# A change to a kernel

A Trainium2 kernel in raw Bass. Each change is traced through the code before it is run; then its result is given, and at the end why.

## The inputs

The reference program's inputs, by name, type and shape:

~~~text
x: float32 [16, 256, 256]
ctx_768: float32 [16, 256, 192]
L0_xattn_Wq: float32 [256, 256]
L0_xattn_Wk: float32 [192, 256]
L0_xattn_Wv: float32 [192, 256]
L0_xattn_Wo: float32 [256, 256]
L0_xattn_bo: float32 [256]
L0_ffn_w_gate: int32 [768, 256]
L0_ffn_w_up: int32 [768, 256]
L0_ffn_w_down: int32 [256, 768]
~~~

## The kernel

This version passes the check below. Parts that the changes do not touch are left out, as marked.

~~~python
import concourse.bass as bass
from concourse import mybir
from contextlib import ExitStack
F32 = mybir.dt.float32
F16 = mybir.dt.float16
I32 = mybir.dt.int32
ALU = mybir.AluOpType
ACT = mybir.ActivationFunctionType
AXX = mybir.AxisListType.X
B, N, D = 16, 256, 256
C = 192
H, HD = 16, 16
FF = 768
P = 128
PAIRS = H // 2
GROUPS = H // 4
U = 512
NU = B * N // U
UT = U // P
TILES = B * N // P
DK = D // P
REST = C - P
CTX_TERMS = 5
assert 2 * REST == P
FT = FF // P
EPS = 1e-5
WS = 16.0
# ... lines 28 to 34 left out
def early(u):
    return isinstance(u, int) and u < 2
def block_program(nc, x, ctx_t, wq, wk, wv, wo, bo, wg, wu, wd, out):
    stack = ExitStack()
    with stack:
        def sb(name, shape, dt, where=stack):
            return where.enter_context(nc.sbuf_tensor(name, shape, dt))
        def sem(name, where=stack):
            return where.enter_context(nc.semaphore(name))
# ... lines 44 to 48 left out
        wo_h = sb("wo_h", [P, DK, D], F16)
        wo_l = sb("wo_l", [P, DK, D], F16)
        q_dram = nc.dram_tensor("q_split", (B, 2, 2, P, N), F16, kind="Internal").ap()
        k_dram = nc.dram_tensor("k_split", (B, 2, 2, P, N), F16, kind="Internal").ap()
        shapes = ([P, DK, FF], [P, DK, FF], [P, FT, D])
# ... lines 54 to 64 left out
        xt_h = [sb(f"xt_h{i}", [P, DK, U], F16) for i in range(2)]
        xt_l = [sb(f"xt_l{i}", [P, DK, U], F16) for i in range(2)]
        norm_buffers = (stats, mean_var, rstd, var_eps, xn, xt_h, xt_l)
        late = sb("late", [P, 3 * FT * U], F16)
        w_split = [late[:, DK * D * i:DK * D * (i + 1)].rearrange("p (k n) -> p k n", k=DK) for i in range(6)]
        rest = late[:, 6 * DK * D:]
        ctx_odd = [rest[:, DK * U * i:DK * U * (i + 1)].rearrange("p (k t) -> p k t", k=DK) for i in range(2)]
        qk_odd = [rest[:, DK * U * (i + 2):DK * U * (i + 3)].rearrange("p (b e t) -> p b e t", b=2, e=2)
# ... lines 73 to 76 left out
        project(nc, x, ctx_t, wq, wk, wv, wo, bo, x1, ident, half, eps, bo_bc, wo_h, wo_l, q_dram, k_dram,
# ... lines 78 to 82 left out
def ctx_terms(w_h, w_l, c_h, c_l):
    return [(w_h, c_h, 0, P), (w_l, c_h, 0, P), (w_h, c_l, 0, P), (w_h, c_h, 1, P), (w_h, c_l, 1, REST)]
# ... lines 85 to 95 left out
def project(nc, x, ctx_t, wq, wk, wv, wo, bo, x1, ident, half, eps, bo_bc, wo_h, wo_l, q_dram, k_dram,
            v_all, q_stack, k_stack, v_pad, norm_buffers, w_split, ctx_odd, qk_odd, q_stored, k_stored, qk_loaded):
    stack = ExitStack()
    with stack:
        def sb(name, shape, dt):
            return stack.enter_context(nc.sbuf_tensor(name, shape, dt))
        def sem(name):
            return stack.enter_context(nc.semaphore(name))
        w_raw = [sb(f"w_raw{i}", [P, DK, D], F32) for i in range(4)]
        wq_h, wq_l, wk_h, wk_l, wv_h, wv_l = w_split
        ctx_raw = [sb(f"ctx_raw{i}", [P, DK, U], F32) for i in range(2)]
        ctx_h = [sb("ctx_h0", [P, DK, U], F16)[:], ctx_odd[0]]
        ctx_l = [sb("ctx_l0", [P, DK, U], F16)[:], ctx_odd[1]]
        stats, mean_var, rstd, var_eps, xn, xt_h, xt_l = norm_buffers
        q_h, q_l, k_h, k_l = ([sb(f"{n}0", [P, 2, 2, N], F16)[:], odd]
                              for n, odd in zip(("q_h", "q_l", "k_h", "k_l"), qk_odd))
        ps_x = stack.enter_context(nc.psum_tensor("ps_x", [P, DK, U], F32))
        ps_q = stack.enter_context(nc.psum_tensor("ps_q", [P, 2, U], F32))
# ... lines 114 to 120 stand in the diff
        consts_ready = sem("consts_ready")
        ident_zero = sem("ident_zero")
        w_hi, w_lo = sem("w_hi"), sem("w_lo")
        stats_done, mv_done, var_done, rstd_done, xn_done = (sem(n) for n in (
            "stats_done", "mv_done", "var_done", "rstd_done", "xn_done"))
        first_ctx_hi, first_ctx_lo, ctx_split = sem("first_ctx_hi"), sem("first_ctx_lo"), sem("ctx_split")
        k_zeroed = sem("k_zeroed")
        xt_ready, xt_hi, xt_lo = sem("xt_ready"), sem("xt_hi"), sem("xt_lo")
        q_ready, q_hi, q_lo = sem("q_ready"), sem("q_hi"), sem("q_lo")
        k_ready, k_hi, k_lo = sem("k_ready"), sem("k_hi"), sem("k_lo")
        v_ready, v_copied = sem("v_ready"), sem("v_copied")
        def walk(eng, step):
            for u in range(2):
                step(u, u, 0, lambda d: u + d >= 0)
# ... lines 135 to 141 left out
        def _(sp):
            def load_unit(u, s):
                sp.dma_start(x1[:, bass.ds(UT * u, UT), :],
                             x[bass.ds(U * u, U), :].rearrange("(t p) d -> p t d", p=P)).then_inc(x_loaded[s], 16)
            def load_ctx(u, s):
                src = ctx_t[:, bass.ds(U * u, U)]
                sp.dma_start(ctx_raw[s][:, 0, :], src[0:P]).then_inc(ctx_loaded[s], 16)
                sp.dma_start(ctx_raw[s][0:REST, 1, :], src[P:C]).then_inc(ctx_loaded[s], 16)
                sp.dma_start(ctx_raw[s][REST:P, 1, :], src[P:C]).then_inc(ctx_loaded[s], 16)
            def store_unit(u, s):
                sp.wait_ge(k_hi, u + 1)
                sp.dma_start(k_dram[bass.ds(2 * u, 2), :, 0].rearrange("b e p t -> p (b e) t"),
                             k_h[s].rearrange("p b e t -> p (b e) t")).then_inc(k_stored[s], 16)
                sp.wait_ge(k_lo, 2 * u + 2)
                sp.dma_start(k_dram[bass.ds(2 * u, 2), :, 1].rearrange("b e p t -> p (b e) t"),
                             k_l[s].rearrange("p b e t -> p (b e) t")).then_inc(k_stored[s], 16)
                sp.wait_ge(q_hi, u + 1)
                sp.dma_start(q_dram[bass.ds(2 * u, 2), :, 0].rearrange("b e p t -> p (b e) t"),
                             q_h[s].rearrange("p b e t -> p (b e) t")).then_inc(q_stored[s], 16)
# ... lines 161 to 174 stand in the diff
            sp.dma_start(w_raw[1][:], wo.rearrange("(k p) n -> p k n", p=P)).then_inc(w_loaded[3], 16)
            sp.dma_start(bo_bc[:], bo.partition_broadcast(P)).then_inc(bo_loaded, 16)
            def step(u, s, turn, has):
                if has(2):
                    if isinstance(u, int) and u == 0:
                        sp.wait_ge(first_ctx_lo, 2)
                    else:
                        sp.wait_ge(ctx_split, 4 * u)
                    load_ctx(u + 2, s)
                if not has(2):
                    sp.wait_ge(k_stored[0], 32)
                    sp.wait_ge(q_stored[0], 32)
                    sp.wait_ge(q_zeroed, 1)
                    load_qk(sp, 0, 0, q_dram, k_dram, q_stack, k_stack, qk_loaded)
                store_unit(u, s)
            walk(sp, step)
            sp.wait_ge(bo_loaded, 16)
        @block.gpsimd
        def _(pool):
# ... lines 194 to 203 left out
            def rstd_unit(u, s):
                pool.wait_ge(mv_done, u + 1)
                if not (isinstance(u, int) and u == 0):
                    pool.wait_ge(rstd_done, u)
                nc.gpsimd.tensor_tensor(var_eps[:], mean_var[s][:, :, 1], eps[:], ALU.add).then_inc(var_done, 1)
                pool.wait_ge(var_done, u + 1)
                nc.gpsimd.tensor_tensor(rstd[s][:], var_eps[:], half[:], ALU.pow).then_inc(rstd_done, 1)
            def split_ctx(u, s):
                for k, rows in ((0, P), (1, REST)):
                    nc.gpsimd.tensor_copy(ctx_h[s][:, k, :], ctx_raw[s][:, k, :]).then_inc(ctx_split, 1)
                    pool.wait_ge(ctx_split, 4 * (u - 1) + 2 * k + 1)
                    nc.gpsimd.tensor_tensor(ctx_l[s][0:rows, k, :], ctx_raw[s][0:rows, k, :],
                                            ctx_h[s][0:rows, k, :], ALU.subtract).then_inc(ctx_split, 1)
            rstd_unit(0, 0)
            pool.wait_ge(ctx_loaded[1], 48)
            split_ctx(1, 1)
# ... lines 220 to 226 stand in the diff
                if not has(-2):
                    for r in range(2 * u, 2 * u + 2):
                        nc.gpsimd.memset(q_stack[r][:].rearrange("p a t -> p (a t)").bitcast(I32), 0).then_inc(q_zeroed, 1)
            walk(pool, step)
        @block.vector
        def _(dve):
            def stats_unit(u, s, turn):
                dve.wait_ge(x_loaded[s], 16 * (turn + 1))
                if not early(u):
                    dve.wait_ge(mv_done, u - 1)
                    dve.wait_ge(xn_done, u - 1)
                    dve.wait_ge(rstd_done, u - 1)
                for t in range(UT):
                    last = nc.vector.bn_stats(stats[s][:, t, :], x1[:, bass.ds(UT * u + t, 1), :].rearrange("p a d -> p (a d)"))
# ... lines 241 to 245 left out
            def normalise_unit(u, s):
                dve.wait_ge(rstd_done, u + 1)
                if not early(u):
                    dve.wait_ge(xt_ready, u - 1)
# ... lines 250 to 254 left out
            def low(dst, ps, hi, scale, done):
                nc.vector.scalar_tensor_tensor(out=dst, in0=ps, scalar=scale, in1=hi,
                                               op0=ALU.mult, op1=ALU.subtract).then_inc(done, 1)
            def xt_low(u, s):
                dve.wait_ge(xt_hi, u + 1)
                low(xt_l[s][:], ps_x[:], xt_h[s][:], 1.0, xt_lo)
            def k_low(u, s, turn):
# ... lines 262 to 264 left out
                for e in range(2):
                    low(k_l[s][:, :, e], ps_k[:, e].rearrange("p (b t) -> p b t", b=2), k_h[s][:, :, e], 1.0 / WS, k_lo)
            def q_low(u, s, turn):
                dve.wait_ge(q_hi, u + 1)
                if not early(u):
                    dve.wait_ge(q_stored[s], 32 * turn)
                for e in range(2):
                    low(q_l[s][:, :, e], ps_q[:, e].rearrange("p (b t) -> p b t", b=2), q_h[s][:, :, e], SC / WS, q_lo)
            def weight_low(n):
                raw, hi, lo = ((w_raw[2], wk_h, wk_l), (w_raw[3], wv_h, wv_l), (w_raw[0], wq_h, wq_l), (w_raw[1], wo_h, wo_l))[n]
                dve.wait_ge(w_hi, 2 * n + 2)
                low(lo[:, 0, :], raw[:, 0, :], hi[:, 0, :], WS, w_lo)
                if n < 2:
                    low(hi[REST:P, 1, :], raw[REST:P, 1, :], hi[REST:P, 1, :], WS, w_lo)
                else:
                    low(lo[:, 1, :], raw[:, 1, :], hi[:, 1, :], WS, w_lo)
            for k, rows in ((0, P), (1, REST)):
# ... lines 282 to 288 stand in the diff
            weight_low(1)
            weight_low(2)
            normalise_unit(0, 0)
            stats_unit(1, 1, 0)
            dve.wait_ge(stats_done, 2)
            aggregate_unit(1, 1)
            def first_step():
                k_low(0, 0, 0)
                xt_low(0, 0)
                stats_unit(2, 0, 1)
                dve.wait_ge(stats_done, 3)
                normalise_unit(1, 1)
                aggregate_unit(2, 0)
                q_low(0, 0, 0)
                xt_low(1, 1)
                weight_low(3)
# ... lines 305 to 321 left out
        def _(act):
            def xt_high(u, s):
                act.wait_ge(xt_ready, u + 1)
                if not early(u):
                    act.wait_ge(q_ready, u - 1)
                nc.scalar.activation(xt_h[s][:], ps_x[:], ACT.Copy).then_inc(xt_hi, 1)
            def k_high(u, s, turn):
                act.wait_ge(k_ready, u + 1)
                if not early(u):
                    act.wait_ge(k_stored[s], 32 * turn)
                nc.scalar.activation(k_h[s].rearrange("p b e t -> p e b t"),
                                     ps_k[:].rearrange("p e (b t) -> p e b t", b=2), ACT.Copy, scale=1.0 / WS).then_inc(k_hi, 1)
            def q_high(u, s, turn):
                act.wait_ge(q_ready, u + 1)
                if not early(u):
                    act.wait_ge(q_stored[s], 32 * turn)
                nc.scalar.activation(q_h[s].rearrange("p b e t -> p e b t"),
                                     ps_q[:].rearrange("p e (b t) -> p e b t", b=2), ACT.Copy, scale=SC / WS).then_inc(q_hi, 1)
            def v_copy(u):
                act.wait_ge(v_ready, u + 1)
                nc.scalar.activation(v_all[:, bass.ds(UT * u, UT), :].rearrange("p t n -> p (t n)"),
# ... lines 343 to 349 stand in the diff
                nc.scalar.activation(k_stack[r][:].rearrange("p a e t -> p (a e t)").bitcast(F32),
# ... lines 351 to 361 stand in the diff
                    act.dma_start(x1[:, bass.ds(UT * (u + 2), UT), :],
                                  x[bass.ds(U * (u + 2), U), :].rearrange("(t p) d -> p t d", p=P)).then_inc(x_loaded[s], 16)
                k_high(u, s, turn)
                if not has(-1):
                    xt_high(0, 0)
                    v_copy(0)
                q_high(u, s, turn)
                if has(1):
                    xt_high(u + 1, 1 - s)
                if has(-1):
                    v_copy(u)
                else:
                    weight_high(3)
                if not has(-2):
                    for r in ((1,), (2, 3))[u]:
# ... lines 377 to 379 left out
        def _(pe):
            def transpose_x(u, s, first):
                pe.wait_ge(xn_done, u + 1)
                if not first:
                    pe.wait_ge(xt_lo, u)
                for k in range(DK):
                    for t in range(UT):
                        last = nc.tensor.transpose(ps_x[:, k, P * t:P * (t + 1)], xn[s][:, t, P * k:P * (k + 1)], ident[:])
                last.then_inc(xt_ready, 1)
            def project_q(u, s, first):
                pe.wait_ge(xt_lo, u + 1)
                if not first:
                    pe.wait_ge(q_lo, 2 * u)
                for e in range(2):
                    cols = slice(P * e, P * (e + 1))
                    for n, (w, v) in enumerate(((wq_h, xt_h), (wq_l, xt_h), (wq_h, xt_l))):
                        for k in range(DK):
                            last = nc.tensor.matmul(ps_q[:, e, :], w[:, k, cols], v[s][:, k, :],
                                                    start=(n + k == 0), stop=(n == 2 and k == DK - 1))
# ... lines 399 to 412 stand in the diff
            def project_v(u, s, first):
                if not first:
                    pe.wait_ge(v_copied, u)
                for t in range(UT):
                    for n, (w, v, k, rows) in enumerate(ctx_terms(wv_h, wv_l, ctx_h[s], ctx_l[s])):
                        last = nc.tensor.matmul(ps_v[:, t // 2, D * (t % 2):D * (t % 2 + 1)],
                                                v[0:rows, k, P * t:P * (t + 1)], w[0:rows, k, :],
                                                start=(n == 0), stop=(n == CTX_TERMS - 1))
                last.then_inc(v_ready, 1)
            def step(u, s, turn, has):
                project_k(u, s, not has(-1))
                if not has(-1):
                    pe.wait_ge(consts_ready, 3)
                    transpose_x(0, 0, True)
                    pe.wait_ge(w_lo, 4)
                    project_v(0, 0, True)
                    pe.wait_ge(w_lo, 6)
# ... lines 430 to 435 left out
def attend_and_feed(nc, x1, ident, bo_bc, wo_h, wo_l, q_dram, k_dram, v_all, q_stack, k_stack, v_pad,
# ... lines 437 to 439 left out
    with stack:
        def sb(name, shape, dt):
            return stack.enter_context(nc.sbuf_tensor(name, shape, dt))
        def sem(name):
            return stack.enter_context(nc.semaphore(name))
# ... lines 445 to 451 left out
        ot_h = sb("ot_h", [P, DK, N], F16)
        ot_l = sb("ot_l", [P, DK, N], F16)
        ps_s = [stack.enter_context(nc.psum_tensor(f"ps_s{i}", [P, 2, 2, N], F32)) for i in range(2)]
        ps_ms = stack.enter_context(nc.psum_tensor("ps_ms", [P, 2, 2, N], F32))
# ... lines 456 to 460 left out
        w_loaded = [sem(f"w_loaded{n}") for n in range(2)]
# ... lines 462 to 464 left out
        max_cleared, v_padded, bo_added = sem("max_cleared"), sem("v_padded"), sem("bo_added")
# ... lines 466 to 474 left out
        def walk_batches(eng, start, step):
# ... lines 476 to 480 left out
            for i in range(start + LOOPS * RING, B):
                step(i, i, lambda d: (i + d) // RING, lambda d: i + d < B)
        wq_h, wq_l, wk_h, wk_l, wv_h, wv_l = w_split
# ... lines 484 to 488 left out
        stats, mean_var, rstd, var_eps, xn, xt_h, xt_l = norm_buffers
        last_xt_h, last_xt_l = xt_h[1], xt_l[1]
# ... lines 491 to 493 left out
        assert (B - 4) % RING == 0
        w32 = [k_stack[n][:].rearrange("p a e t -> p (a e t)").bitcast(F32)[:, 0:DK * FF]
               .rearrange("p (k n) -> p k n", n=w16[n].shape[2]) for n in range(3)]
        silu = [sb(f"feed_silu{i}", [P, U], F32) for i in range(2)]
        assert 2 * FT * U + 2 * DK * U <= TILES * D
        v_flat = v_all[:].rearrange("p t n -> p (t n)")
        hid_f = [v_flat[:, FT * U * i:FT * U * (i + 1)].rearrange("p (f t) -> p f t", f=FT) for i in range(2)]
        xt_f = [v_flat[:, 2 * FT * U + DK * U * i:2 * FT * U + DK * U * (i + 1)].rearrange("p (k t) -> p k t", k=DK)
                for i in range(2)]
        hid_h = [late[:, FT * U * i:FT * U * (i + 1)].rearrange("p (f t) -> p f t", f=FT) for i in range(2)]
        hid_l = [late[:, 2 * FT * U:].rearrange("p (f t) -> p f t", f=FT),
                 probs[1][:].rearrange("p a e k q -> p (a e k q)")[:, 0:FT * U // 2].bitcast(F16)
                 .rearrange("p (f t) -> p f t", f=FT)]
        ps_x = ps_ms[:].rearrange("p e h k -> p e (h k)")
# ... lines 508 to 512 left out
        xt_ready, xt_full, xt_hi, xt_lo = sem("feed_xt_ready"), sem("feed_xt_full"), sem("feed_xt_hi"), sem("feed_xt_lo")
        gu_ready, silu_done, hid_done, hid_hi, hid_lo = (sem("feed_" + n) for n in (
            "gu_ready", "silu_done", "hid_done", "hid_hi", "hid_lo"))
# ... lines 516 to 527 left out
        def _(sp):
# ... lines 529 to 531 left out
            def load_w_chunk(c):
# ... lines 533 to 535 left out
                sp.dma_start(w_chunk(c), w.rearrange("(k p) n -> p k n", p=P)[:, parts * (c % 2):parts * (c % 2 + 1)]).then_inc(w_loaded[c % 2], 16)
            def step(i, r, turn, has):
# ... lines 538 to 545 left out
                if not has(3):
                    n = i - (B - 3)
# ... lines 548 to 560 left out
            last = bass.ds(B - 2, 2)
# ... lines 562 to 581 left out
            for r in range(RING):
                sp.wait_ge(qk_loaded[r], 16 * QK_DMAS * B // RING)
                sp.wait_ge(max_loaded[r], 16 * B // RING)
            def unit_step(u, s, has):
                if has(1):
                    sp.wait_ge(y_done, u + 1)
                    sp.dma_start(out[bass.ds(U * u, U), :].rearrange("(t p) d -> p t d", p=P),
                                 x1[:, bass.ds(UT * u, UT), :]).then_inc(stored[s], 16)
                else:
                    for h in range(2):
                        sp.wait_ge(y_done, NU + h)
                        rows = bass.ds(U * u + U // 2 * h, U // 2)
# ... lines 594 to 599 left out
        def _(pool):
            def pad_v(b, r):
                nc.gpsimd.tensor_copy(v_pad[r][:, :, :, 0:HD],
                                      v_all[:, bass.ds(2 * b, 2), :].rearrange("p t (h d) -> p t h d", h=H)).then_inc(v_padded, 1)
# ... lines 604 to 626 left out
            for c in range(6):
                parts = w16[c // 2].shape[1] // 2
                pool.wait_ge(w_loaded[c % 2], 16 * (c // 2 + 1))
# ... lines 630 to 651 left out
        def _(dve):
# ... lines 653 to 673 left out
            def residual_attn(b):
# ... lines 675 to 677 left out
                nc.vector.scalar_tensor_tensor(out=tiles, in0=ps_c, scalar=1.0 / WS, in1=tiles,
                                               op0=ALU.mult, op1=ALU.add).then_inc(res_done, 1)
            def step(i, r, turn, has):
                for p in range(PAIRS):
# ... lines 682 to 696 left out
                        if p == 4:
                            ot_low(i - 1)
                        if p == 7:
                            residual_attn(i - 1)
                    if not has(1):
                        if p == 0:
                            stats_unit(0, 0, True)
                        if p == 1:
                            dve.wait_ge(stats_done, 1)
                            aggregate_unit(0, 0)
                        if p == 3:
                            normalise_unit(0, 0, True)
                        if p == 5:
                            stats_unit(1, 1, True)
                        if p == 6:
                            dve.wait_ge(stats_done, 2)
                            aggregate_unit(1, 1)
                        if p == 7:
                            xt_low(0, 0)
            def stats_unit(u, s, first):
                if not first:
                    dve.wait_ge(mv_done, u - 1)
                    dve.wait_ge(xn_done, u - 1)
                    dve.wait_ge(rstd_done, u - 1)
                for t in range(UT):
                    last = nc.vector.bn_stats(stats[s][:, t, :], x1[:, bass.ds(UT * u + t, 1), :].rearrange("p a d -> p (a d)"))
                last.then_inc(stats_done, 1)
            def aggregate_unit(u, s):
                for t in range(UT):
                    last = nc.vector.bn_aggr(mean_var[s][:, t, :], stats[s][:, t, :])
                last.then_inc(mv_done, 1)
            def normalise_unit(u, s, first):
                dve.wait_ge(rstd_done, u + 1)
                if not first:
                    dve.wait_ge(xt_ready, u - 1)
# ... lines 732 to 736 left out
            def xt_low(u, s):
                dve.wait_ge(xt_hi, u + 1)
                nc.vector.tensor_tensor(xt_l[s][:], ps_x, xt_h[s][:], ALU.subtract).then_inc(xt_lo, 1)
            def hidden(u, s, f, first):
                dve.wait_ge(silu_done, FT * u + f + 1)
                if f == 0 and first:
                    dve.wait_ge(v_padded, B)
                if f == 0 and not first:
                    dve.wait_ge(y_ready, u - 1)
                    dve.wait_ge(hid_hi, FT * (u - 1))
                nc.vector.scalar_tensor_tensor(out=hid_f[s][:, f, :], in0=ps_u[f % 2], scalar=W_SCALE * HS,
                                               in1=silu[f % 2][:], op0=ALU.mult, op1=ALU.mult).then_inc(hid_done, 1)
            def hidden_low(u, s, f):
                dve.wait_ge(hid_hi, FT * u + f + 1)
                nc.vector.tensor_tensor(hid_l[s][:, f, :], hid_f[s][:, f, :], hid_h[s][:, f, :],
                                        ALU.subtract).then_inc(hid_lo, 1)
            def residual_ff(u):
                dve.wait_ge(y_ready, u + 1)
                tiles = x1[:, bass.ds(UT * u, UT), :].rearrange("p t d -> p (t d)")
                nc.vector.scalar_tensor_tensor(out=tiles, in0=ps_y.rearrange("p t d -> p (t d)"),
                                               scalar=W_SCALE / HS, in1=tiles,
# ... lines 758 to 763 stand in the diff
                            normalise(B - 1, f - 1)
                        if f == 4:
                            ot_low(B - 1)
                        if f == 5:
# ... lines 768 to 774 stand in the diff
                            xt_low(u + 1, 1 - s)
                        if has(2) and has(-1):
                            stats_unit(u + 2, s, False)
                            dve.wait_ge(stats_done, u + 3)
                        if has(-1):
                            residual_ff(u - 1)
                        if has(2) and has(-1):
                            aggregate_unit(u + 2, s)
                if not has(-1):
                    stats_unit(u + 2, s, False)
                hidden_low(u, s, FT - 1)
                if not has(-1):
                    dve.wait_ge(stats_done, u + 3)
                    aggregate_unit(u + 2, s)
            def last_low(e, ps, hi, lo, scale, high, low):
                dve.wait_ge(high, e + 1)
                nc.vector.scalar_tensor_tensor(out=lo[:, :, e], in0=ps[:, e], scalar=scale,
                                               in1=hi[:, :, e], op0=ALU.mult, op1=ALU.subtract).then_inc(low, 1)
            nc.vector.tensor_copy(diag[:], ident[0:2, 0:2].unsqueeze(2).to_broadcast([2, 2, N])).then_inc(diag_made, 1)
            dve.wait_ge(max_cleared, 2)
            for n in range(PAIRS + 4):
                reduce_pair(n // PAIRS, n // PAIRS, n % PAIRS, True)
                if n in (1, 3):
                    last_low((n - 1) // 2, ps_s[0], last_k_h, last_k_l, 1.0 / WS, last_k_hi, last_k_lo)
                if n in (5, 7):
                    last_low((n - 5) // 2, ps_s[1], last_q_h, last_q_l, SC / WS, last_q_hi, last_q_lo)
# ... lines 801 to 809 left out
        def _(act):
# ... lines 811 to 817 left out
            def copy_pv(b, g, first):
# ... lines 819 to 821 left out
                nc.scalar.activation(o_t[:, g, :], ps_o[:, 0:N], ACT.Copy).then_inc(pv_copied, 1)
            def ot_high(b, first):
# ... lines 824 to 826 left out
                nc.scalar.activation(ot_h[:].rearrange("p k t -> p (k t)"), ps_c, ACT.Copy).then_inc(ot_hi, 1)
            def copy_max(b, r, turn):
                act.wait_ge(max_transposed, b + 1)
                if turn is not None:
                    act.wait_ge(max_loaded[(r + 2) % RING], 16 * turn)
                nc.scalar.activation(max_t[r % 2][:], ps_o[0:2 * H, N:N + P], ACT.Copy).then_inc(max_copied, 1)
            def step(i, r, turn, has):
                for p in range(PAIRS):
                    if p == 0 and has(-1):
                        copy_pv(i - 1, 3, False)
                    if has(0):
                        if p in (2, 4, 6):
                            copy_pv(i, p // 2 - 1, not has(-1))
                        exp_pair(i, p, not has(-1))
                    if p == 3 and has(-1):
                        ot_high(i - 1, not has(-2))
# ... lines 843 to 857 stand in the diff
                    act.wait_ge(hid_done, FT * u + f - 1)
                nc.scalar.activation(silu[f % 2][:], ps_g[f % 2], ACT.Silu, scale=W_SCALE).then_inc(silu_done, 1)
            def hidden_high(u, s, f, first):
                act.wait_ge(hid_done, FT * u + f + 1)
                if f == 0 and not first:
                    act.wait_ge(y_ready, u - 1)
                    act.wait_ge(hid_lo, FT * (u - 1))
# ... lines 865 to 879 stand in the diff
                nc.scalar.activation(hi[:, :, e], ps[:, e], ACT.Copy, scale=scale).then_inc(high, 1)
            act.wait_ge(k_stored[1], 32 * (NU // 2 - 1))
            act.wait_ge(q_stored[1], 32 * (NU // 2 - 1))
            last_high(0, ps_s[0], last_k_h, 1.0 / WS, last_k_ready, last_k_hi)
            last_high(1, ps_s[0], last_k_h, 1.0 / WS, last_k_ready, last_k_hi)
            last_high(0, ps_s[1], last_q_h, SC / WS, last_q_ready, last_q_hi)
            last_high(1, ps_s[1], last_q_h, SC / WS, last_q_ready, last_q_hi)
            copy_max(0, 0, None)
            for h in range(2):
                act.wait_ge(last_v_ready, 2 * h + 2)
# ... lines 890 to 895 stand in the diff
            def score_for_max(b, r, turn, p, first, halves=(0, 1)):
                if p == 0 and 0 in halves:
                    pe.wait_ge(qk_loaded[r], 16 * QK_DMAS * (turn + 1))
                for h in halves:
                    if not (first and p == 0):
                        pe.wait_ge(half_reduced, H * b + 2 * p + h - 1)
                    nc.tensor.matmul(ps_m[h].rearrange("q e k -> q (e k)"), q_stack[r][0:ROW_MAX, p, P * h:P * (h + 1)],
                                     k_stack[r][0:ROW_MAX, p, :, :].rearrange("r e k -> r (e k)"),
                                     start=True, stop=True).then_inc(half_scored, 1)
            def score_pair(b, r, turn, p, first):
                if p == 0:
                    pe.wait_ge(max_loaded[r], 16 * (turn + 1))
                if not (first and p < 2):
                    pe.wait_ge(pair_exp, PAIRS * b + p - 1)
# ... lines 910 to 914 left out
            def weigh_values(b, r, g, first):
                if g == 0:
                    pe.wait_ge(v_padded, b + 1)
# ... lines 918 to 925 left out
            def transpose_max(b, r):
                pe.wait_ge(half_reduced, H * b + H)
                if not (isinstance(b, int) and b == 0):
# ... lines 929 to 938 left out
            def transpose_o(b):
                pe.wait_ge(normed, 2 * b + 2)
                for k in range(DK):
# ... lines 942 to 945 left out
            def project_o(b, halves=(0, 1)):
                if 0 in halves:
                    pe.wait_ge(ot_lo, b + 1)
                for h in halves:
                    for n, (o, w) in enumerate(((ot_h, wo_h), (ot_h, wo_l), (ot_l, wo_h))):
                        for k in range(DK):
                            last = nc.tensor.matmul(ps_c[:, D * h:D * (h + 1)], o[:, k, P * h:P * (h + 1)], w[:, k, :],
                                                    start=(n + k == 0), stop=(n == 2 and k == DK - 1))
# ... lines 954 to 960 left out
            def step(i, r, turn, has):
                for p in range(PAIRS):
# ... lines 963 to 969 left out
                            pe.wait_ge(res_done, i - 1)
                        back(i - 1, p - 1)
                    if p == 3 and has(-1):
                        transpose_o(i - 1)
                    if p == 4 and has(1):
                        transpose_max(i + 1, (r + 1) % RING)
                    if p in (5, 7) and has(-1):
                        project_o(i - 1, (p // 2 - 2,))
                    if p in (2, 4, 6) and has(0):
                        weigh_values(i, r % RING, p // 2 - 1, not has(-1))
                    if p == 4 and not has(1):
                        pe.wait_ge(half_reduced, H * B)
                        transpose_x(0, 0, True)
            def transpose_x(u, s, first):
# ... lines 984 to 989 stand in the diff
                last.then_inc(xt_ready, 1)
# ... lines 991 to 996 stand in the diff
                    pe.wait_ge(hid_done, FT * u + f - 1)
                for n, ps in ((0, ps_g), (1, ps_u)):
                    terms = [(w16[n], xt_h[s]), (w16[n], xt_l[s])] if split else [(w32[n], xt_f[s])]
                    for m, (w, v) in enumerate(terms):
                        for k in range(DK):
                            last = nc.tensor.matmul(ps[f % 2], w[:, k, P * f:P * (f + 1)], v[:, k, :],
                                                    start=(m + k == 0), stop=(m == len(terms) - 1 and k == DK - 1))
                last.then_inc(gu_ready, 1)
            def down(u, s, first, split):
                pe.wait_ge(hid_lo, FT * u + FT)
                if first:
                    pe.wait_ge(res_done, B)
                else:
                    pe.wait_ge(y_done, u)
                terms = [(hid_h[s], w16[2]), (hid_l[s], w16[2])] if split else [(hid_f[s], w32[2])]
                for t in range(UT):
                    for m, (v, w) in enumerate(terms):
                        for f in range(FT):
                            last = nc.tensor.matmul(ps_y[:, t, :], v[:, f, P * t:P * (t + 1)], w[:, f, :],
                                                    start=(m + f == 0), stop=(m == len(terms) - 1 and f == FT - 1))
                last.then_inc(y_ready, 1)
            def down_last(u, s, split):
                pe.wait_ge(y_done, u)
                terms = [(hid_h[s], w16[2]), (hid_l[s], w16[2])] if split else [(hid_f[s], w32[2])]
                def products(t, parts):
                    for f in parts:
                        for m, (v, w) in enumerate(terms):
                            last = nc.tensor.matmul(ps_y[:, t, :], v[:, f, P * t:P * (t + 1)], w[:, f, :],
                                                    start=(m + f == 0), stop=(m == len(terms) - 1 and f == FT - 1))
                    return last
                pe.wait_ge(hid_lo, FT * u + FT - 1)
                for t in (0, 2):
                    products(t, range(FT - 1))
                pe.wait_ge(hid_lo, FT * u + FT)
                products(0, (FT - 1,))
                products(1, range(FT)).then_inc(y_ready, 1)
                products(2, (FT - 1,))
                products(3, range(FT)).then_inc(y_ready, 1)
            def whole(split):
                def unit_step(u, s, has):
                    for f in range(FT):
                        gate_up(u, s, f, not has(-1), split)
                        if f == 2 and has(1):
                            transpose_x(u + 1, 1 - s, False)
                        if f == 3 and has(-1):
                            down(u - 1, 1 - s, not has(-2), split)
                        if not has(-1):
                            if f == 0:
                                weigh_values(B - 1, (B - 1) % RING, GROUPS - 1, False)
                            if f == 1:
                                pe.wait_ge(res_done, B - 1)
                                back(B - 1, 0)
                            if f == 2:
                                back(B - 1, 1)
                            if f == 3:
                                transpose_o(B - 1)
                            if f == 5:
                                project_o(B - 1)
                walk_units(pe, unit_step)
                down_last(NU - 1, 1, split)
# ... lines 1057 to 1062 left out
            def last_k(part):
                e, second = part // 2, part % 2
                for n in range(3 * second, 3 + 2 * second):
                    w, v, k, rows = ctx_terms(wk_h, wk_l, last_ctx_h, last_ctx_l)[n]
# ... lines 1067 to 1071 left out
            def last_q(part):
                e, second = part // 2, part % 2
                products = [(w, v, k) for w, v in ((wq_h, last_xt_h), (wq_l, last_xt_h), (wq_h, last_xt_l))
                            for k in range(DK)]
# ... lines 1076 to 1098 left out
def kernel(**inputs):
# ... lines 1100 to 1105 left out
    arrays = {
        "x": _np.asarray(inputs["x"]).reshape(B * N, D),
        "ctx_t": _np.asarray(inputs["ctx_768"]).transpose(2, 0, 1).reshape(C, B * N),
        "wq": by_row(inputs["L0_xattn_Wq"]),
        "wk": by_row(inputs["L0_xattn_Wk"]),
        "wv": inputs["L0_xattn_Wv"],
# ... lines 1112 to 1121 left out
    out = nc.dram_tensor("out_0_dram", (B * N, D), _mybir.dt.float32, kind="ExternalOutput").ap()
    block_program(nc, *args, out)
    r = _run(nc, [arrays], core_ids=[0])
    return r.results[0]["out_0_dram"].reshape(B, N, D)
~~~

## The check

Each version is built for the chip and then run in the instruction-level simulator with its race detector on. The run must end, and the outputs must be finite and agree with the reference within bounds. A version can fail by a data race, a semaphore race, a deadlock, NaN or inf, wrong values, a read of memory that it has not written, or a refusal by the build. The simulator fills memory that was never written with NaN and refuses most reads of bytes that still belong to an earlier tile.

## Change 1, to the kernel above

~~~diff
--- before.py
+++ after.py
@@ -114,7 +114,7 @@
         ps_k = stack.enter_context(nc.psum_tensor("ps_k", [P, 2, U], F32))
         ps_v = stack.enter_context(nc.psum_tensor("ps_v", [P, 2, U], F32))
         w_loaded = [sem(f"w_loaded_{n}") for n in ("k", "v", "q", "o")]
-        bo_loaded = sem("bo_loaded")
+        first_loaded, bo_loaded = sem("first_loaded"), sem("bo_loaded")
         x_loaded = [sem(f"x_loaded{i}") for i in range(2)]
         ctx_loaded = [sem(f"ctx_loaded{i}") for i in range(2)]
         q_zeroed = sem("q_zeroed")
@@ -161,14 +161,16 @@
                 sp.wait_ge(q_lo, 2 * u + 2)
                 sp.dma_start(q_dram[bass.ds(2 * u, 2), :, 1].rearrange("b e p t -> p (b e) t"),
                              q_l[s].rearrange("p b e t -> p (b e) t")).then_inc(q_stored[s], 16)
-            def load_kv_weight(n, raw, src):
-                sp.dma_start(raw[:, 0, :], src[0:P, :]).then_inc(w_loaded[n], 16)
-                sp.dma_start(raw[0:REST, 1, :], src[P:C, :]).then_inc(w_loaded[n], 16)
-                sp.dma_start(raw[REST:P, 1, :], src[P:C, :]).then_inc(w_loaded[n], 16)
-            load_ctx(0, 0)
-            load_kv_weight(0, w_raw[2], wk)
+            sp.dma_start(ctx_raw[0][:, 0, :], ctx_t[0:P, 0:U]).then_inc(first_loaded, 16)
+            sp.dma_start(w_raw[2][:, 0, :], wk[0:P, :]).then_inc(first_loaded, 16)
+            sp.dma_start(ctx_raw[0][0:REST, 1, :], ctx_t[P:C, 0:U]).then_inc(ctx_loaded[0], 16)
+            sp.dma_start(ctx_raw[0][REST:P, 1, :], ctx_t[P:C, 0:U]).then_inc(ctx_loaded[0], 16)
+            sp.dma_start(w_raw[2][0:REST, 1, :], wk[P:C, :]).then_inc(w_loaded[0], 16)
+            sp.dma_start(w_raw[2][REST:P, 1, :], wk[P:C, :]).then_inc(w_loaded[0], 16)
             load_unit(0, 0)
-            load_kv_weight(1, w_raw[3], wv)
+            sp.dma_start(w_raw[3][:, 0, :], wv[0:P, :]).then_inc(w_loaded[1], 16)
+            sp.dma_start(w_raw[3][0:REST, 1, :], wv[P:C, :]).then_inc(w_loaded[1], 16)
+            sp.dma_start(w_raw[3][REST:P, 1, :], wv[P:C, :]).then_inc(w_loaded[1], 16)
             sp.dma_start(w_raw[0][:], wq.rearrange("(k p) n -> p k n", p=P)).then_inc(w_loaded[2], 16)
             load_ctx(1, 1)
             load_unit(1, 1)
@@ -220,7 +222,7 @@
             rstd_unit(1, 1)
             def step(u, s, turn, has):
                 if has(2):
-                    pool.wait_ge(ctx_loaded[s], 48 * turn + 96)
+                    pool.wait_ge(ctx_loaded[s], 48 * turn + (80 if s == 0 else 96))
                     pool.wait_ge(v_ready, u + 1)
                     rstd_unit(u + 2, s)
                     split_ctx(u + 2, s)
@@ -282,7 +284,11 @@
                 dve.wait_ge(first_ctx_hi, k + 1)
                 nc.vector.tensor_tensor(ctx_l[0][0:rows, k, :], ctx_raw[0][0:rows, k, :], ctx_h[0][0:rows, k, :],
                                         ALU.subtract).then_inc(first_ctx_lo, 1)
-            weight_low(0)
+                dve.wait_ge(w_hi, k + 1)
+                if k == 0:
+                    low(wk_l[:, 0, :], w_raw[2][:, 0, :], wk_h[:, 0, :], WS, w_lo)
+                else:
+                    low(wk_h[REST:P, 1, :], w_raw[2][REST:P, 1, :], wk_h[REST:P, 1, :], WS, w_lo)
             stats_unit(0, 0, 0)
             dve.wait_ge(stats_done, 1)
             aggregate_unit(0, 0)
@@ -343,7 +349,7 @@
                                      ps_v[:].rearrange("p a b -> p (a b)"), ACT.Copy, scale=1.0 / WS).then_inc(v_copied, 1)
             def weight_high(n):
                 raw, hi = ((w_raw[2], wk_h), (w_raw[3], wv_h), (w_raw[0], wq_h), (w_raw[1], wo_h))[n]
-                act.wait_ge(w_loaded[n], 48 if n < 2 else 16)
+                act.wait_ge(w_loaded[n], 48 if n == 1 else 16)
                 nc.scalar.activation(hi[:, 0, :], raw[:, 0, :], ACT.Copy, scale=WS).then_inc(w_hi, 1)
                 nc.scalar.activation(hi[:, 1, :], raw[:, 1, :], ACT.Copy, scale=WS).then_inc(w_hi, 1)
             def zero_k(r):
@@ -351,11 +357,17 @@
                                      ident[:, 0:1].to_broadcast([P, PAIRS * N]), ACT.Copy, scale=0.0).then_inc(k_zeroed, 1)
             act.wait_ge(consts_ready, 3)
             zero_k(0)
-            act.wait_ge(ctx_loaded[0], 48)
-            for k in range(DK):
+            def first_ctx_high(k):
                 nc.scalar.activation(ctx_h[0][:, k, :], ctx_raw[0][:, k, :], ACT.Copy).then_inc(first_ctx_hi, 1)
-            for n in range(3):
-                weight_high(n)
+            act.wait_ge(first_loaded, 32)
+            first_ctx_high(0)
+            nc.scalar.activation(wk_h[:, 0, :], w_raw[2][:, 0, :], ACT.Copy, scale=WS).then_inc(w_hi, 1)
+            act.wait_ge(ctx_loaded[0], 32)
+            first_ctx_high(1)
+            act.wait_ge(w_loaded[0], 32)
+            nc.scalar.activation(wk_h[:, 1, :], w_raw[2][:, 1, :], ACT.Copy, scale=WS).then_inc(w_hi, 1)
+            weight_high(1)
+            weight_high(2)
             def step(u, s, turn, has):
                 if has(2):
                     act.wait_ge(x_loaded[s], 16 * turn + 16)
@@ -399,14 +411,17 @@
                 last.then_inc(q_ready, 1)
             def project_k(u, s, first):
                 if first:
-                    pe.wait_ge(first_ctx_lo, 2)
-                    pe.wait_ge(w_lo, 2)
+                    pe.wait_ge(first_ctx_lo, 1)
+                    pe.wait_ge(w_lo, 1)
                 else:
                     pe.wait_ge(ctx_split, 4 * u)
                     pe.wait_ge(k_lo, 2 * u)
                 for e in range(2):
                     cols = slice(P * e, P * (e + 1))
                     for n, (w, v, k, rows) in enumerate(ctx_terms(wk_h, wk_l, ctx_h[s], ctx_l[s])):
+                        if first and e == 0 and n == 3:
+                            pe.wait_ge(first_ctx_lo, 2)
+                            pe.wait_ge(w_lo, 2)
                         last = nc.tensor.matmul(ps_k[:, e, :], w[0:rows, k, cols], v[0:rows, k, :],
                                                 start=(n == 0), stop=(n == CTX_TERMS - 1))
                 last.then_inc(k_ready, 1)
@@ -758,6 +773,9 @@
                                                op0=ALU.mult, op1=ALU.add).then_inc(y_done, 1)
             def unit_step(u, s, has):
                 for f in range(FT):
+                    early_low = f == FT - 1 and not has(1)
+                    if early_low:
+                        hidden_low(u, s, f - 1)
                     hidden(u, s, f, not has(-2))
                     if not has(-1):
                         if f in (1, 2):
@@ -768,7 +786,7 @@
                             residual_attn(B - 1)
                     if f == 0 and has(1):
                         normalise_unit(u + 1, 1 - s, not has(-1))
-                    if f > 0:
+                    if f > 0 and not early_low:
                         hidden_low(u, s, f - 1)
                     if f == 3:
                         if has(1):
@@ -843,15 +861,16 @@
                     if p == 4 and has(1):
                         copy_max(i + 1, (r + 1) % RING, turn(-1) + 1 if has(-1) else None)
                     if p == 5 and not has(1):
-                        xt_copy(0, 0, True)
-            def xt_copy(u, s, first):
+                        xt_high(0, 0, True)
+            def xt_high(u, s, first):
                 act.wait_ge(xt_ready, u + 1)
-                if first:
+                if not first:
+                    act.wait_ge(gu_ready, FT * (u - 1))
+                nc.scalar.activation(xt_h[s][:], ps_x, ACT.Copy).then_inc(xt_hi, 1)
+            def xt_whole(u, s):
+                if isinstance(u, int) and u == 0:
                     act.wait_ge(v_padded, B)
-                else:
-                    act.wait_ge(gu_ready, FT * (u - 1))
                 nc.scalar.activation(xt_f[s][:], ps_x, ACT.Copy).then_inc(xt_full, 1)
-                nc.scalar.activation(xt_h[s][:], ps_x, ACT.Copy).then_inc(xt_hi, 1)
             def gate_silu(u, f, first):
                 act.wait_ge(gu_ready, FT * u + f + 1)
                 if not (first and f < 2):
@@ -865,15 +884,19 @@
                 nc.scalar.activation(hid_h[s][:, f, :], hid_f[s][:, f, :], ACT.Copy).then_inc(hid_hi, 1)
             def unit_step(u, s, has):
                 for f in range(FT):
+                    early_high = f == FT - 1 and not has(1)
+                    if early_high:
+                        hidden_high(u, s, f - 1, False)
                     gate_silu(u, f, not has(-1))
                     if f == 0 and not has(-1):
                         copy_pv(B - 1, GROUPS - 1, False)
                     if f == 4 and not has(-1):
                         ot_high(B - 1, False)
-                    if f > 0:
+                    if f > 0 and not early_high:
                         hidden_high(u, s, f - 1, not has(-2))
                     if f == 2 and has(1):
-                        xt_copy(u + 1, 1 - s, not has(-1))
+                        xt_high(u + 1, 1 - s, not has(-1))
+                        xt_whole(u + 1, 1 - s)
                 hidden_high(u, s, FT - 1, False)
             def last_high(e, ps, hi, scale, ready, high):
                 act.wait_ge(ready, e + 1)
@@ -890,6 +913,7 @@
                 nc.scalar.activation(v_all[:, TILES - 4 + 2 * h:TILES - 2 + 2 * h, :].rearrange("p t n -> p (t n)"),
                                      ps_s[0][:, h].rearrange("p a b -> p (a b)"), ACT.Copy, scale=1.0 / WS).then_inc(last_v_copied, 1)
             walk_batches(act, 2, step)
+            xt_whole(0, 0)
             walk_units(act, unit_step)
         @block.tensor
         def _(pe):
@@ -984,6 +1008,7 @@
                 pe.wait_ge(xn_done, u + 1)
                 if not first:
                     pe.wait_ge(xt_lo, u)
+                    pe.wait_ge(xt_full, u)
                 for k in range(DK):
                     for t in range(UT):
                         last = nc.tensor.transpose(ps_x[:, k, P * t:P * (t + 1)], xn[s][:, t, P * k:P * (k + 1)], ident[:])
@@ -991,6 +1016,8 @@
             def gate_up(u, s, f, first, split):
                 if f == 0:
                     pe.wait_ge(xt_lo, u + 1)
+                    if not split:
+                        pe.wait_ge(xt_full, u + 1)
                 if first and f < 2:
                     pe.wait_ge(pair_exp, PAIRS * B - 1 + f)
                 else:
~~~

### Trace

1. The diff, hunk by hunk.
- New semaphore `first_loaded`.
- SP: ctx unit 0 and wk rows 0:128 signal `first_loaded`. Their k=1 halves signal `ctx_loaded[0]` and `w_loaded[0]`. wv is written out inline.
- Pool: the threshold for s=0 becomes 48*turn+80.
- DVE: `weight_low(0)` is interleaved with the first context low parts.
- ACT: the wait in `weight_high` changes, and the first context and wk high parts are interleaved.
- PE: `project_k` starts on half operands.
- DVE and ACT: in the last feed unit, the low and high parts of slice 4 move ahead of slice 5.
- ACT: `xt_copy` splits into `xt_high` and `xt_whole`, and `xt_whole(0, 0)` follows `walk_batches`.
- PE: new `xt_full` waits in `transpose_x` and `gate_up`.

2. First-load counts. `first_loaded` gets 16+16, and ACT waits for 32. `ctx_loaded[0]` gets 32, and ACT waits for 32. `w_loaded[0]` gets 32, and ACT waits for 32. Could a later DMA fill one of these counts? `load_ctx(2, 0)` follows `sp.wait_ge(first_ctx_lo, 2)`. DVE reaches that value only after `first_ctx_hi` 2, which ACT gives after its wait for 32. Each wait asks for the full sum of its DMAs, as the Trainium skill requires in its DMA page (only the full count means that the data landed).

3. Pool threshold. For s=0 the total before unit 2 is 32+48=80, and turn 0 waits for 80. Unit 4 brings 128 = 48+80. For s=1, 48+48=96 is unchanged. The k=0 part of unit 0 no longer counts here, and its reads finish before SP reloads the buffer.

4. ACT and DVE start. `w_hi` becomes 1 after `wk_h[:, 0]`, 2 after `wk_h[:, 1]`, 4 after wv and 6 after wq. `weight_low(1)` and `weight_low(2)` wait for 4 and 6, so the counts hold. DVE at k=0 waits for `first_ctx_hi` 1 and `w_hi` 1, then writes `wk_l[:, 0]`. At k=1 it waits for 2 and 2, then rewrites `wk_h[64:128, 1]` in place. `w_lo` reads 1, then 2. ACT never waits on DVE in this stretch, so no cycle forms.

5. `project_k` first trip. Terms 0, 1 and 2 all have k=0 and use `wk_h`, `wk_l`, `ctx_h` and `ctx_l` at k=0. `first_ctx_lo` 1 and `w_lo` 1 cover those writes. Terms 3 and 4 have k=1, and `n == 3` at e=0 waits for 2 and 2. At e=1 those waits have already passed. ACT and DVE may meanwhile write k=1 columns, which are different bytes. The accumulation group stays `start` at n=0 and `stop` at n=4 in bank e.

6. Does the early slice 4 deadlock in the last unit? Take base 42 for u=7. DVE at f=4 raises `hid_done` to 47. ACT at f=5 runs `hidden_high(4)`, which waits for 47, and raises `hid_hi` to 47. DVE then runs `hidden_low(4)`, waiting for `hid_hi` 47, and `hidden(5)` waits for `silu_done` 48. `gate_silu(5)` needs `gu_ready` 48 and `hid_done` 46. PE's `gate_up(5)` likewise waits for 46. No link points backwards. `hid_lo` 47 still means slices 0 to 4, as `down_last` expects, and the guards skip the second call for slice 4.

7. `xt_full` counts. `xt_whole(0, 0)` makes 1, and unit 0 at f=2 makes 2. `transpose_x(1, ...)` waits for `xt_lo` 1 and `xt_full` 1. `gate_up` of unit 0 without split waits for `xt_full` 1. `xt_whole(0, 0)` depends on `v_padded` 16, which Pool reaches from batch work, and precedes `walk_units` on ACT. The last unit waits for 8, and eight copies exist. PE does not overwrite `ps_x` before both readers finish.

8. Is `xt_f` safe? It aliases `v_all`. `xt_whole(0, 0)` waits for `v_padded` B, and unit 1 follows it on ACT's strict FIFO. From unit 2 on, `xt_high` waits for `gu_ready, FT * (u - 1)` just ahead, and for u=2 that is 6, so the gate products of unit 0 have read `xt_f[0]`. `xt_high(0, 0)` no longer waits for `v_padded`, but it writes `xt_h[0]`, outside `v_all`.

9. The split also reverses two reads. Before, ACT read `ps_x` for `xt_f`, then for `xt_h`, and only the second gave `xt_hi`. DVE's `xt_low` waits for `xt_hi`, so it ran after both. Now `xt_hi` comes before `xt_whole`. Can DVE and ACT read `ps_x` together?

10. Steady units first. ACT at f=2 issues `xt_high` and `xt_whole`, then `gate_silu(3)` at f=3. DVE calls `xt_low(u + 1, 1 - s)` at f=3, after `hidden(3)`, whose wait is `silu_done` FT*u+4. That increment comes from an ACT instruction behind `xt_whole`. ACT is in order, so the reads do not overlap in these units.

11. Unit 0 differs. ACT runs `xt_high(0, 0, True)` at p=5 of batch 15, then the exponentials of pairs 6 and 7, then `xt_whole(0, 0)`. DVE runs `residual_attn(14)` and `xt_low(0, 0)` at p=7. Its printed wait is `xt_hi` 1, given at p=5. `xt_whole` waits only for `v_padded` 16, from Pool. The printed lines order neither read against the other. `ps_x` is `ps_ms`, [128, 1024] fp32, 4096 bytes or two banks, and both instructions sweep both banks in all four quadrants.

12. Is a pair of reads harmless? Neither changes a byte, so a plain read/write race test would see nothing. The Trainium skill's PSUM page says that ScalarE and VectorE accesses to one bank and quadrant at the same time collide, reads against reads included, with wrong data for the readers. Both come near the end of the same batch, each about a microsecond long, so overlap is plausible. Whether the simulator's detector counts two reads is not shown.

13. Weighing. Loads, counts, slice order and buffer reuse close. The remaining fault is the unordered pair of `ps_x` reads in unit 0, `xt_low(0, 0)` on DVE and `xt_whole(0, 0)` on ACT, a PSUM bank conflict. Deadlock and wrong values find no support. The forecast is a bank conflict reported as a race, held with modest confidence because a detector that ignores read pairs would let this version pass.

Verdict before the run: it fails with a data race (chance of passing: 45 in 100).

### Result

The version failed with a data race.

~~~text
PsumBankConflict: PSUM bank conflict (core 0): DVE READ(ps_ms) and the earlier Activation READ(ps_ms) both use PSUM bank 4, partitions 0-31, and nothing orders them: the earlier instruction is Activation instruction #279 and engine DVE is only synchronized with Activation instructions through #275.
Prior Instruction I-3066 : ACT Activation wait:S[v_padded]>=16 out=[dt.float32@v_all_set+6144:[[8192, 128], [1, 1024]]] in=[dt.float32@ps_ms_set:[[1024, 128], [1, 1024]], 0, 1, 0] func=ActivationFunctionType.Copy  update:S[feed_xt_full]++1
Current Instruction I-2183 : DVE TensorTensor wait:S[feed_xt_hi]>=1 out=[dt.float16@xt_l0_set:[[1024, 128], [1, 1024]]] in=[dt.float32@ps_ms_set:[[1024, 128], [1, 1024]], dt.float16@xt_h0_set:[[1024, 128], [1, 1024]]] op=AluOpType.subtract  update:S[feed_xt_lo]++1
~~~

## Trying a fix

Step 11 found this fault. The message's ACT Activation with `feed_xt_full` is `xt_whole(0, 0)`; its DVE TensorTensor with `feed_xt_hi` >= 1 is `xt_low(0, 0)`; both read ps_ms, bank 4. ACT needs an `xt_lo` wait for unit 0 only, since step 10 orders later units oppositely.

~~~diff
--- before.py
+++ after.py
@@ -871,4 +871,5 @@
                 if isinstance(u, int) and u == 0:
                     act.wait_ge(v_padded, B)
+                    act.wait_ge(xt_lo, 1)
                 nc.scalar.activation(xt_f[s][:], ps_x, ACT.Copy).then_inc(xt_full, 1)
             def gate_silu(u, f, first):
~~~

`xt_lo` 1 comes from the completed DVE read, so ACT's `xt_whole(0, 0)` follows it. DVE needs only `xt_hi` 1 and earlier batch work, which precede this wait on ACT, so no cycle shows. The second `xt_lo` increment follows `silu_done` 4, issued by ACT after the wait. PE still waits for `xt_full` before overwriting `ps_x`. The remaining risk is a left-out dependency or another conflict hidden behind this one; both look smaller than the evidence for closure. Chance of passing: 88 in 100.

The patched version passed the check.

The run confirms that `act.wait_ge(xt_lo, 1)` orders the unit 0 reads without deadlock or a further fault; the patched version was not run on a chip. It cures the fault: it gives up the overlap of those two reads, which is the conflict itself, and fixes their order with DVE first. Later units keep their order through `silu_done`, so no other place needs mending. The hunks of change 1 passed together; none was proven alone.

## Why change 1 failed

The rule that decides the case comes from the message and the Trainium skill's PSUM page: two engines may not use one bank and quadrant together, reads against reads included. Before the change, `xt_copy` gave `xt_hi` on its second read of `ps_x`, so `xt_low`, which waits for `xt_hi`, ran after both.

A chip is exposed too (not run): where the reads overlap, the same page gives `PSUM_COLLISION`, status 1004 and mostly wrong data for the readers.

The trace in hindsight. The forecast was right, and by the real cause. Step 11 decided it, and step 12 supplied the rule on two reads; both hold. The recount agrees: `ctx_loaded[0]` 32+48=80 once the load of unit 2 has landed, `w_hi` 2, 4, 6, `hid_done` 47 in unit 7, `xt_full` 1 to 8, two banks for `ps_x`. The result settles step 12's doubt whether the detector counts two reads; it does. Step 7's claim that Pool reaches `v_padded` 16 from batch work leaned partly on left-out lines; the pass of the patched version, which keeps that wait, bears it out. Step 11 was rightly limited to printed lines, since part of DVE's p=7 work is left out.

To carry over. When a PSUM access moves behind the semaphore that releases another engine's access to the same bank and quadrant, check that the two are still ordered, even where both are reads. Check the first unit apart from the steady ones, where another wait may cover it.
